# A change to a kernel

A Trainium2 kernel in Tile for eight cores. Each change is traced through the code before it is run; then its result is given, and at the end why.

## The inputs

From the reference program:

~~~python
kernel_name = 'mk_prb_d2_jaxref_r8_631ba5'
~~~

The reference program's inputs, by name, type and shape, before any split over the cores:

~~~text
L0_attn_x: bfloat16 [2, 1024, 128]
L0_attn_Wq: bfloat16 [128, 128]
L0_attn_bq: bfloat16 [128]
L0_attn_Wk: bfloat16 [128, 128]
L0_attn_bk: bfloat16 [128]
L0_attn_Wv: bfloat16 [128, 128]
L0_attn_bv: bfloat16 [128]
L0_attn_Wo: bfloat16 [128, 128]
L0_attn_bo: bfloat16 [128]
L0_ffn_Wr: bfloat16 [8, 128]
L0_ffn_W1: bfloat16 [8, 128, 512]
L0_ffn_b1: bfloat16 [8, 512]
L0_ffn_W2: bfloat16 [8, 512, 128]
L0_ffn_b2: bfloat16 [8, 128]
L1_attn_Wq: bfloat16 [1024, 128]
L1_attn_Wk: bfloat16 [256, 128]
L1_attn_Wv: bfloat16 [256, 128]
L1_attn_Wo: bfloat16 [128, 1024]
L1_ffn_W_in: bfloat16 [2040, 128]
L1_ffn_b_in: bfloat16 [2040]
L1_ffn_W_out: bfloat16 [128, 2040]
~~~

## The kernel

This version passes the check below. Parts that the changes do not touch are left out, as marked.

~~~python
import math
from contextlib import ExitStack
import numpy as np
from concourse import bass, mybir
F32 = mybir.dt.float32
BF = mybir.dt.bfloat16
I16 = mybir.dt.int16
U16 = mybir.dt.uint16
U8 = mybir.dt.uint8
A = mybir.AluOpType
AF = mybir.ActivationFunctionType
AX = mybir.AxisListType
ds = bass.ds
GRP = [list(range(8))]
HS = ("core_b", "hbm")
NCOUNT = 5
LIM0 = 80.0
LIM1 = 120.0
ASET = "natural_log_exp_and_others"
WAVES = [(7, 4), (6, 5), (3, 2), (1, 0)]
ACT_TILES = (2, 2, 4, 4)
VC = (0, 8, 16, 24)
ORDER = [
    ("F1",), ("A", 0), ("C", 0, 0), ("F2", 0), ("A", 1), ("F2", 1), ("C", 0, 1), ("R",), ("C", 0, 2), ("C", 1, 0), ("C", 0, 3), ("A", 2),
    ("C", 1, 1), ("C", 0, 4), ("F3", 0), ("C", 1, 2), ("X", 0), ("A", 3), ("C", 2, 0), ("C", 1, 3), ("P", 0), ("F3", 1), ("C", 2, 1),
    ("C", 1, 4), ("X", 1), ("C", 2, 2), ("P", 1), ("C", 2, 3), ("C", 3, 0), ("C", 2, 4), ("C", 3, 1),
    ("X", 2), ("C", 3, 2), ("GA",), ("P", 2), ("EA",), ("C", 3, 3), ("C", 3, 4), ("X", 3), ("GB",), ("P", 3), ("EB",),
]
CT = 60.0
BITS = 128.0 / math.log(2.0)
SHIFT = 40.0
# ... lines 32 to 45 left out
def _norm_ppf(p):
    lo, hi = -8.0, 8.0
    for _ in range(80):
        m = 0.5 * (lo + hi)
        if 0.5 * (1.0 + math.erf(m / math.sqrt(2.0))) < p:
            lo = m
        else:
            hi = m
    return 0.5 * (lo + hi)
def _tables():
    S, DH = 1024, 64
# ... lines 57 to 60 left out
    cs = np.stack([np.cos(emb2), np.sin(emb2)], 1).astype(np.float32)
    zt = np.zeros((128, 4, 4, 8), np.float32)
# ... lines 63 to 76 left out
def kernel(tc, ins, outs):
    nc = tc.nc
    V, S, G, T, SY = nc.vector, nc.scalar, nc.gpsimd, nc.tensor, nc.sync
# ... lines 80 to 85 left out
    with ExitStack() as st:
        cp = st.enter_context(tc.tile_pool(name="cp", bufs=1))
        ps0 = ExitStack()
        lp = ps0.enter_context(tc.tile_pool(name="lp", bufs=1))
        wk0 = ps0.enter_context(tc.tile_pool(name="wk0", bufs=2))
        ps = ps0.enter_context(tc.tile_pool(name="ps", bufs=1, space=bass.MemoryType.PSUM))
        def big(name="big"):
            return ps.tile([128, 1024], F32, name=name, tag="big", bufs=2)
        def cntp(name="cnt"):
            return ps.tile([128, 512], F32, name=name, tag="cnt", bufs=2)
        def tpp(name="tp"):
            return ps.tile([128, 8, 128], BF, name=name, tag="tp", bufs=1)
        def pvp(name="pv"):
            return ps.tile([128, 512], F32, name=name, tag="pv", bufs=1)
        man = ExitStack()
        after = None
# ... lines 102 to 107 left out
        xb = lp.tile([128, 8, 128], BF, name="xb")
        xo = lp.tile([128, 2, 128], BF, name="xo")
        SY.dma_start(out=xo[:], in_=x[0, ds(jj * 256, 256), :].rearrange("(n p) d -> p n d", p=128))
        SY.dma_start(out=xb[:], in_=x[0].rearrange("(n p) d -> p n d", p=128))
        wr = lp.tile([8, 128], BF, name="wr")
        S.dma_start(out=wr[:], in_=ins["L0_ffn_Wr"][:, :])
        b1 = lp.tile([8, 512], BF, name="b1")
        S.dma_start(out=b1[:], in_=ins["L0_ffn_b1"][:, :])
        wqkv = lp.tile([96, 128], BF, name="wqkv")
        S.dma_start(out=wqkv[0:32], in_=ins["L0_attn_Wq"][:, :])
        S.dma_start(out=wqkv[32:64], in_=ins["L0_attn_Wk"][:, :])
        S.dma_start(out=wqkv[64:96], in_=ins["L0_attn_Wv"][:, :])
        ident = cp.tile([128, 128], BF, name="ident")
        G.dma_start(out=ident[:], in_=id_d[:, :])
        tri = cp.tile([128, 128], BF, name="tri")
        G.dma_start(out=tri[:], in_=tri_d[:, :])
        w1 = lp.tile([128, 8, 512], BF, name="w1")
        w2 = lp.tile([128, 8, 4, 128], BF, name="w2")
        brow = lp.tile([1, 3, 128], BF, name="brow")
        V.memset(brow[:], 0.0)
        b2 = lp.tile([9, 128], BF, name="b2")
# ... lines 129 to 141 left out
        wo0 = lp.tile([128, 128], BF, name="wo0")
        SY.dma_start(out=wo0[:], in_=ins["L0_attn_Wo"][:, :])
        wq1 = lp.tile([128, 2, 128], BF, name="wq1")
        SY.dma_start(out=wq1[:], in_=ins["L1_attn_Wq"][:, :].rearrange("(c p) d -> p c d", p=128))
        wkv1 = lp.tile([128, 128], BF, name="wkv1")
        SY.dma_start(out=wkv1[0:64], in_=ins["L1_attn_Wk"][:, :])
        SY.dma_start(out=wkv1[64:128], in_=ins["L1_attn_Wv"][:, :])
        wo1 = lp.tile([128, 256], BF, name="wo1")
        SY.dma_start(out=wo1[:], in_=ins["L1_attn_Wo"][:, :])
        zt = cp.tile([128, 4, 4, 8], F32, name="zt")
        SY.dma_start(out=zt[:], in_=zt_d[:, :, :, :])
        win = lp.tile([128, 16, 128], BF, name="win")
        SY.dma_start(out=win[:, 0:15, :], in_=ins["L1_ffn_W_in"][0:1920, :].rearrange("(n p) d -> p n d", p=128))
        SY.dma_start(out=win[0:120, 15, :], in_=ins["L1_ffn_W_in"][1920:2040, :])
        wout = cp.tile([128, 2040], BF, name="wout")
        SY.dma_start(out=wout[:], in_=ins["L1_ffn_W_out"][:, :])
        ones = cp.tile([1, 128], BF, name="ones")
        V.memset(ones[:], 1.0)
        ones2 = cp.tile([2, 128], BF, name="ones2")
        V.memset(ones2[:], 1.0)
        onec = cp.tile([128, 1], BF, name="onec")
        V.memset(onec[:], 1.0)
        epsb = cp.tile([128, 1], F32, name="epsb")
        V.memset(epsb[:], 1e-5)
        shb = cp.tile([128, 1], F32, name="shb")
        V.memset(shb[:], -SHIFT)
        wpad = lp.tile([128, 2, 128], BF, name="wpad")
        V.memset(wpad[:], 0.0)
        vaug = lp.tile([128, 8, 4, 9], BF, name="vaug")
        V.memset(vaug[:], 1.0)
        cT = lp.tile([9, 256], BF, name="cT")
        V.memset(cT[:], 1.0)
        kTm = lp.tile([128, 4, 1024], BF, name="kTm")
        G.memset(kTm[:], 0.0)
        sel4 = lp.tile([128, 4], BF, name="sel4")
# ... lines 177 to 179 left out
        it128 = cp.tile([128, 8], F32, name="it128")
        for n in range(8):
            G.memset(it128[:, n : n + 1], 128.0 * n)
        sel2 = cp.tile([128, 2], BF, name="sel2")
# ... lines 184 to 186 left out
        gm = cp.tile([128, 8, 130], BF, name="gm")
        G.memset(gm[:], 0.0)
        negm = cp.tile([128, 128], BF, name="negm")
        G.tensor_scalar(negm[:], tri[:], -1.0, 3.0e30, A.add, A.mult)
        nbig = cp.tile([128, 128], BF, name="nbig")
        G.tensor_scalar(nbig[:], ident[:], -30720.0, None, A.mult)
        cs = cp.tile([128, 2, 1024], BF, name="cs")
        G.dma_start(out=cs[:], in_=cs_d[:, :, :])
        def ln_stats(srcs, n, tag):
            mv = cp.tile([128, n, 2], F32, name="mv" + tag)
            for k, s in enumerate(srcs):
                bs = wk0.tile([128, 6], F32, name="bs" + tag, tag="bs", bufs=4)
                V.bn_stats(bs[:], s)
                V.bn_aggr(mv[:, k, :], bs[:])
            rstd = cp.tile([128, n], F32, name="rstd" + tag)
            S.activation(rstd[:], mv[:, :, 1], AF.Ln, bias=epsb[:])
            S.activation(rstd[:], rstd[:], AF.Exp, scale=-0.5)
            return mv, rstd
        def hilo(dst_f, dst_hl, src, mv, rs):
            for k in range(2):
                V.tensor_scalar(dst_f[:, k, :], src[:, k, :], mv[:, k, 0:1], rs[:, k : k + 1], A.subtract, A.mult)
            V.tensor_copy(dst_hl[:, 0], dst_f[:])
            V.tensor_tensor(dst_hl[:, 1], dst_f[:], dst_hl[:, 0], A.subtract)
        def score_scale(qn, kn, base, limit, tpf, cntf, tag):
            mx = cp.tile([128, 2], BF, name="mx" + tag)
# ... lines 212 to 215 left out
            m1 = cp.tile([2, 1], F32, name="m1" + tag)
            V.tensor_reduce(m1[:], tp[0:2, 0, :], AX.X, A.max)
            dg = cp.tile([2, 2], BF, name="dg" + tag)
# ... lines 219 to 221 left out
            pr = cp.tile([128, 2], F32, name="pr" + tag)
            V.tensor_copy(pr[:], pb[:, 0:2])
            pq = cp.tile([128, 1], F32, name="pq" + tag)
            V.tensor_scalar(pq[:], pr[:, 0:1], pr[:, 1:2], 1e-12, A.mult, A.max)
            fl = cp.tile([128, 1], F32, name="fl" + tag)
            V.tensor_scalar(fl[:], pq[:], (limit / base) ** 2, None, A.is_gt)
            sc = cp.tile([128, 1], F32, name="sc" + tag)
# ... lines 229 to 231 left out
        xof = lp.tile([128, 2, 128], F32, name="xof")
        xohl = lp.tile([128, 2, 2, 128], BF, name="xohl")
        xoT = lp.tile([128, 2, 256], BF, name="xoT")
        wrT = lp.tile([128, 8], BF, name="wrT")
        comb = lp.tile([128, 2, 8], F32, name="comb")
        combb = lp.tile([128, 2, 8], BF, name="combb")
        b1T = lp.tile([128, 4, 8], F32, name="b1T")
        tp = tpp()
# ... lines 240 to 245 left out
        tp = tpp()
# ... lines 247 to 254 left out
        m8 = lp.tile([128, 2, 8], F32, name="m8")
        ex = lp.tile([128, 2, 8], F32, name="ex")
        mk = lp.tile([128, 2, 8], F32, name="mk")
        nm = lp.tile([128, 2], F32, name="nm")
        sm = lp.tile([128, 2], F32, name="sm")
# ... lines 260 to 269 left out
        tp = tpp()
# ... lines 271 to 274 left out
        mine = lp.tile([128, 256], BF, name="mine")
        mineb = lp.tile([128, 256], BF, name="mineb")
        yacc = lp.tile([128, 2, 128], F32, name="yacc")
        S.preload_act_table(AF.Gelu)
        def expert(e):
            ph = big("hT")
            for m in range(4):
                o = ph[:, 256 * m : 256 * m + 256]
                T.matmul(o, w1[:, e, 128 * m : 128 * m + 128], xoT[:, 0, :], start=True, stop=True)
            hT = wk0.tile([128, 4, 256], BF, name="hT", tag="hT")
            for m in range(4):
                S.activation(hT[:, m, :], ph[:, 256 * m : 256 * m + 256], AF.Gelu, bias=b1T[:, m, e : e + 1])
            return hT
# ... lines 288 to 308 left out
        xn = lp.tile([128, 8, 128], BF, name="xn")
        xnT = lp.tile([128, 1024], BF, name="xnT")
        wvT = lp.tile([128, 32], BF, name="wvT")
        qkT = lp.tile([128, 2, 1024], BF, name="qkT")
        bcol = lp.tile([128, 2], F32, name="bcol")
        bvb = lp.tile([128, 32], F32, name="bvb")
        qsq = lp.tile([128, 2, 1024], BF, name="qsq")
# ... lines 316 to 336 left out
        def prep_b(n, c):
            cl = slice(512 * c, 512 * c + 512)
            pq = pvp("pq")
            T.matmul(pq[:], wpad[:, n, :], xnT[:, cl], start=True, stop=True)
            V.tensor_scalar(qkT[:, n, cl], pq[:], bcol[:, n : n + 1], None, A.add)
            G.tensor_tensor(qsq[:, n, cl], qkT[:, n, cl], qkT[:, n, cl], A.mult)
            if n == 1:
                for h in range(4):
                    hp = slice(32 * h, 32 * h + 8)
                    V.tensor_copy(kTm[hp, h, cl], qkT[hp, 1, cl])
        def prep_c():
            pvv = pvp()
            for k in range(8):
                T.matmul(pvv[:, 32 * k : 32 * k + 32], xnT[:, 128 * k : 128 * k + 128], wvT[:], start=True, stop=True)
            V.tensor_tensor(
                vaug[:, :, :, 0:8],
                pvv[:, 0:256].rearrange("p (n h e) -> p n h e", h=4, e=8),
                bvb[:].rearrange("p (h e) -> p h e", e=8).unsqueeze(1).broadcast_to([128, 8, 4, 8]),
                A.add,
            )
        def prep_d():
            pn = pvp("pn")
            for n in range(2):
                for k in range(8):
                    T.matmul(
                        pn[:, 32 * n + 4 * k : 32 * n + 4 * k + 4], qsq[:, n, 128 * k : 128 * k + 128], sel4[:], start=True, stop=True
                    )
            return score_scale(pn[:, 0:32], pn[:, 32:64], 1.0 / math.sqrt(8.0), LIM0, tpp, pvp, "a")
        wo0T = cp.tile([128, 128], BF, name="wo0T")
        wq1T = cp.tile([128, 256], BF, name="wq1T")
        wq1R = cp.tile([128, 256], BF, name="wq1R")
        wk1T = cp.tile([128, 128], BF, name="wk1T")
        wk1R = cp.tile([128, 128], BF, name="wk1R")
        wv1T = cp.tile([128, 64], BF, name="wv1T")
        wo1T = cp.tile([128, 2, 128], BF, name="wo1T")
# ... lines 372 to 409 left out
        everym = lp.tile([128, 8, 256], BF, name="everym")
# ... lines 411 to 414 left out
        def norm0(h, pv):
            pvr = pv[:, 0:72].rearrange("p (i e) -> p i e", e=9)
            rec = wk0.tile([128, 8, 1], F32, name="rec0", tag="rec0")
            V.reciprocal(rec[:], pvr[:, :, 8:9])
            V.tensor_tensor(
                mineb[:].rearrange("p (i h e) -> p i h e", h=4, e=8)[:, :, h, :],
                pvr[:, :, 0:8],
                rec[:].broadcast_to([128, 8, 8]),
                A.mult,
            )
        def pv0(h, pts):
            pv = pvp()
            for i in range(8):
                for j in range(i + 1):
                    T.matmul(
                        pv[:, 9 * i : 9 * i + 9],
                        pts[j][:, 128 * (i - j) : 128 * (i - j) + 128],
                        vaug[:, j, h, :],
                        start=(j == 0),
                        stop=(j == i),
                    )
            norm0(h, pv)
        winT = cp.tile([128, 16, 128], BF, name="winT")
        woutT = cp.tile([128, 16, 128], BF, name="woutT")
        winTf = winT[:].rearrange("p a b -> p (a b)")
        winLo = cp.tile([128, 2040], BF, name="winLo")
# ... lines 441 to 453 left out
        def prep_wout():
            for c in range(2):
                tp = tpp()
                for k in range(8):
                    n = c * 8 + k
                    w = 120 if n == 15 else 128
                    T.transpose(tp[0:w, k, :], wout[:, 128 * n : 128 * n + w], ident[:])
                if c == 0:
                    V.tensor_copy(woutT[:, 0:8, :], tp[:])
                else:
                    V.tensor_copy(woutT[:, 8:15, :], tp[:, 0:7, :])
                    V.tensor_copy(woutT[0:120, 15, :], tp[0:120, 7, :])
        prev = None
        for h in range(4):
            pts = []
            for j in range(8):
# ... lines 470 to 482 left out
                pt = wk0.tile([128, n], BF, name="pt%d" % j, tag="pt%d" % j)
# ... lines 484 to 492 left out
        f0 = cp.tile([1, 1], mybir.dt.int32, name="f0")
        V.tensor_copy(f0[:], fl0[0:1, :])
        r0 = nc.values_load(f0[0:1, 0:1])
        with tc.If(r0 > 0, preferred_fallthrough_block=False):
            io = wk0.tile([128, 1024], I16, name="ios", tag="pt0")
            G.iota(io[:], [[1, 1024]], base=0, channel_multiplier=-1)
            with tc.For_i(0, 8, 1) as i:
                mb = wk0.tile([128, 1024], BF, name="mbs", tag="hT")
                V.tensor_scalar(mb[:], io[:], it128[:, ds(i, 1)], -3.0e30, A.is_gt, A.mult)
                pv = pvp("pvs")
                for h in range(4):
# ... lines 504 to 508 left out
                    nx = wk0.tile([128, 1], F32, name="nx", tag="nx")
                    V.tensor_reduce(nx[:], sp[:], AX.X, A.max)
                    V.tensor_scalar(nx[:], nx[:], -1.0 / math.sqrt(8.0), None, A.mult)
                    p = wk0.tile([128, 1024], BF, name="ps0", tag="pt0")
# ... lines 513 to 516 left out
                    pT = wk0.tile([128, 8, 128], BF, name="psT", tag="hT")
# ... lines 518 to 521 left out
                rec = wk0.tile([128, 4, 1], F32, name="recs", tag="recs")
# ... lines 523 to 529 left out
        every = lp.tile([128, 8, 256], BF, name="every")
# ... lines 531 to 534 left out
        moe4 = lp.tile([128, 4, 2, 128], BF, name="moe4")
        V.tensor_copy(moe4[:].rearrange("p r k d -> p r (k d)"), everym[:, ds(bb * 4, 4), :])
        att4 = lp.tile([128, 8, 4, 32], BF, name="att4")
# ... lines 538 to 541 left out
        attT = lp.tile([128, 8, 128], BF, name="attT")
        tp = tpp()
# ... lines 544 to 557 left out
        xn1 = lp.tile([128, 8, 128], BF, name="xn1")
        nb1 = lp.tile([128, 8], F32, name="nb1")
# ... lines 560 to 565 left out
        x1o = cp.tile([128, 2, 128], F32, name="x1o")
        V.tensor_copy(x1o[:], x1[:, ds(jj * 2, 2), :])
        mvo1 = cp.tile([128, 2, 2], F32, name="mvo1")
        rso1 = cp.tile([128, 2], F32, name="rso1")
        V.tensor_copy(mvo1[:], mv1[:, ds(jj * 2, 2), :])
        V.tensor_copy(rso1[:], rs1[:, ds(jj * 2, 2)])
        xn1T = cp.tile([128, 1024], BF, name="xn1T")
        tp = tpp()
# ... lines 574 to 577 left out
        l1 = st.enter_context(tc.tile_pool(name="l1", bufs=1))
        wk = st.enter_context(tc.tile_pool(name="wk", bufs=2))
        ps = st.enter_context(tc.tile_pool(name="ps1", bufs=1, space=bass.MemoryType.PSUM))
        def sps(name="s1"):
            return ps.tile([128, 512], F32, name=name, tag="s1", bufs=3)
        def cntp(name="cnt", par=0):
            return ps.tile([128, 512], F32, name=name, tag="cn%d" % (par % 2), bufs=1)
        def tpp(name="tp"):
            return ps.tile([128, 8, 128], BF, name=name, tag="tp1", bufs=1)
        def pvp(name="pv"):
            return ps.tile([128, 512], F32, name=name, tag="pv1", bufs=2)
        S.preload_act_table(AF.Silu)
        qT = l1.tile([128, 2, 1024], BF, name="qT")
        kT = l1.tile([128, 1024], BF, name="kT")
        xn1o = l1.tile([128, 2, 128], F32, name="xn1o")
        x1hl = l1.tile([128, 2, 2, 128], BF, name="x1hl")
        x1oT = l1.tile([128, 2, 256], BF, name="x1oT")
        acts = [l1.tile([128, 8, 255], BF, name="act%d" % k) for k in range(2)]
        hilo(xn1o, x1hl, x1o, mvo1, rso1)
        tp = tpp()
        for v in range(2):
            for k in range(2):
                T.transpose(tp[:, 2 * v + k, :], x1hl[:, v, k, :], ident[:])
        V.tensor_copy(x1oT[:].rearrange("p v t -> p (v t)"), tp[:, 0:4, :].rearrange("p a b -> p (a b)"))
        V.memset(x1oT[0:1, 1, :], 1.0)
        def ffn_1(n):
            k, n0 = n // 4, 510 * (n % 4)
            pf = pvp("ff")
            T.matmul(pf[:, 0:510], x1oT[:, 0, 128 * k : 128 * k + 128], winTf[:, n0 : n0 + 510], start=True, stop=False)
            T.matmul(pf[:, 0:510], x1oT[:, 1, 128 * k : 128 * k + 128], winLo[:, n0 : n0 + 510], start=False, stop=True)
            S.activation(acts[k][:].rearrange("p t n -> p (t n)")[:, n0 : n0 + 510], pf[:, 0:510], AF.Silu)
        sq1 = l1.tile([128, 3, 1024], BF, name="sq1")
        ffq = list(range(8))
        for m, (wa, wb, dst) in enumerate((
            (wk1T[:], wk1R[:], kT[:]),
            (wq1T[:, 0:128], wq1R[:, 0:128], qT[:, 0, :]),
            (wq1T[:, 128:256], wq1R[:, 128:256], qT[:, 1, :]),
        )):
            for c in range(2):
                cl = slice(512 * c, 512 * c + 512)
                parts = []
                for n, w in enumerate((wa, wb)):
                    p = sps("proj")
                    T.matmul(p[:], w, xn1T[:, cl], start=True, stop=True)
                    pe = wk.tile([128, 512], BF, name="ropee", tag="ropee", bufs=4)
                    S.copy(pe[:], p[:])
                    if n == 0:
                        G.tensor_tensor(sq1[:, m, cl], pe[:], pe[:], A.mult)
                    r = wk.tile([128, 512], BF, name="ropep", tag="ropep", bufs=4)
                    V.tensor_tensor(r[:], pe[:], cs[:, n, cl], A.mult)
                    parts.append(r)
                V.tensor_tensor(dst[:, cl], parts[0][:], parts[1][:], A.add)
                for _ in range((0, 1, 1, 2, 2, 2)[2 * m + c]):
                    ffn_1(ffq.pop(0))
        v1 = l1.tile([128, 8, 65], BF, name="v1")
        G.memset(v1[:], 1.0)
        pvv = cntp()
        for k in range(8):
            T.matmul(pvv[:, 64 * k : 64 * k + 64], xn1T[:, 128 * k : 128 * k + 128], wv1T[:], start=True, stop=True)
        V.tensor_copy(v1[:, :, 0:64], pvv[:].rearrange("p (n e) -> p n e", e=64))
        TT_ = l1.tile([128, 4, 2, 8], F32, name="TT_")
        TL_ = l1.tile([128, 4, 2, 8], F32, name="TL_")
        TH_ = l1.tile([128, 4, 2, 8], F32, name="TH_")
        def moments():
            ktok = l1.tile([128, 8, 129], BF, name="ktok")
            G.memset(ktok[:, :, 128:129], 8.0)
            tp = tpp()
            for k in range(8):
                T.transpose(tp[:, k, :], kT[:, 128 * k : 128 * k + 128], ident[:])
            V.tensor_copy(ktok[:, :, 0:128], tp[:])
            for i0, i1 in ((4, 8), (0, 4)):
# ... lines 649 to 653 left out
                for t in range(2):
                    hp = slice(64 * t, 64 * t + 64)
                    pgr = pg[hp, 0 : 65 * (i1 - i0)].rearrange("p (i e) -> p i e", e=65)
                    V.tensor_copy(gm[hp, i0:i1, 64 * t : 64 * t + 64], pgr[:, :, 0:64])
                    V.tensor_copy(gm[hp, i0:i1, 128 + t], pgr[:, :, 64])
            m2 = l1.tile([128, 4, 8], F32, name="m2")
            mu = l1.tile([128, 4, 8], F32, name="mu")
            mm = l1.tile([128, 4, 8], F32, name="mm")
            pm = pvp("pm")
            pmu = pm[:, 0:32].rearrange("p (w t) -> p w t", w=4)
            pm2 = pm[:, 32:64].rearrange("p (w t) -> p w t", w=4)
            for w in range(4):
                yt = cntp("yt", w)
                for g, i in enumerate(WAVES[w]):
                    T.matmul(
                        yt[:, 256 * g : 256 * g + 256], gm[:, i, 0:128], qT[:, :, 128 * i : 128 * i + 128], start=True, stop=True
                    )
                zz = wk.tile([128, 2, 2, 128], BF, name="zz", tag="zz")
                for g, i in enumerate(WAVES[w]):
# ... lines 673 to 678 left out
                for g, i in enumerate(WAVES[w]):
                    for u in range(2):
                        t0 = 4 * g + 2 * u
                        T.matmul(
                            pmu[:, w, t0 : t0 + 2], qT[:, u, 128 * i : 128 * i + 128], gm[:, i, 128:130],
                            start=True, stop=True, skip_group_check=True,
                        )
                        T.matmul(pm2[:, w, t0 : t0 + 2], zz[:, g, u, :], sel2[:], start=True, stop=True, skip_group_check=True)
            V.tensor_tensor(mu[:], pmu, zt[:, :, 2, :], A.mult)
            V.tensor_tensor(m2[:], pm2, zt[:, :, 2, :], A.mult)
            V.tensor_tensor(mm[:], mu[:], mu[:], A.mult)
            V.tensor_tensor(m2[:], m2[:], mm[:], A.subtract)
            V.tensor_scalar(m2[:], m2[:], 1e-12, None, A.max)
            S.activation(m2[:], m2[:], AF.Ln)
            S.activation(m2[:], m2[:], AF.Exp, scale=0.5)
            V.tensor_scalar(mu[:], mu[:], BITS, 16256.0 - 5.5 - SHIFT * BITS, A.mult, A.add)
            V.tensor_tensor(mm[:], m2[:], zt[:, :, 0, :], A.mult)
            V.tensor_tensor(TT_[:, :, 0, :], mm[:], mu[:], A.add)
            V.tensor_tensor(m2[:], m2[:], zt[:, :, 1, :], A.mult)
            V.tensor_tensor(TL_[:, :, 0, :], TT_[:, :, 0, :], m2[:], A.subtract)
            V.tensor_tensor(TH_[:, :, 0, :], TT_[:, :, 0, :], m2[:], A.add)
            G.memset(TL_[:, :, 1, :], CT + 42.0)
            G.memset(TH_[:, :, 1, :], CT - 42.0)
        def score_range():
            pn = cntp("pn", 1)
            for k in range(8):
                kc = slice(128 * k, 128 * k + 128)
                T.matmul(pn[:, 32 + k : 33 + k], sq1[0:64, 0, kc], sel2[0:64, 0:1], start=True, stop=True)
                for u in range(2):
                    T.matmul(pn[:, 4 * k + 2 * u : 4 * k + 2 * u + 2], sq1[:, 1 + u, kc], sel2[:], start=True, stop=True)
            return score_scale(pn[:, 0:32], pn[:, 32:40], 0.125, LIM1, tpp, pvp, "b")
        mone = l1.tile([128, 8], F32, name="mone")
        G.memset(mone[:], -1.0)
        UE = V
        iot = l1.tile([128, 9], F32, name="iot")
        for r in range(9):
            G.memset(iot[:, r : r + 1], float(r))
        viol = l1.tile([128, 36], F32, name="viol")
        G.memset(viol[:], 0.0)
        kT2 = l1.tile([128, 2, 1024], BF, name="kT2")
        G.memset(kT2[:], 0.0)
        for t in range(2):
            G.tensor_copy(kT2[64 * t : 64 * t + 64, t, :], kT[64 * t : 64 * t + 64, :])
        sA = l1.tile([128, 8, 128], BF, name="sA")
        sB = l1.tile([128, 2, 128], BF, name="sB")
        W = []
        for w in range(4):
            d = {}
            d["TL"], d["TH"], d["TT"] = TL_[:, w], TH_[:, w], TT_[:, w]
            d["cand"] = l1.tile([128, 8, 9], F32, name="cand%d" % w)
            G.memset(d["cand"][:, :, 0:1], 65536.0)
            d["thr"] = l1.tile([128, 8], F32, name="thr%d" % w)
            d["e"] = [
                l1.tile([128, 4, 128 * (i + 1)], BF, name="e%d" % i)
                for i in WAVES[w]
            ]
            W.append(d)
        def stage_a(w):
            d = W[w]
            for g, i in enumerate(WAVES[w]):
                N = 128 * (i + 1)
                e = d["e"][g]
                for h in range(4):
                    hb = 64 * (h % 2)
                    for c in range(0, N, 512):
                        wd = min(512, N - c)
                        last = c + wd == N
                        sp = sps("s1")
                        T.matmul(
                            sp[:, 0:wd],
                            qT[hb : hb + 64, h // 2, 128 * i : 128 * i + 128],
                            kT[hb : hb + 64, c : c + wd],
                            start=True,
                            stop=not last,
                            skip_group_check=True,
                        )
                        if last:
                            T.matmul(sp[:, wd - 128 : wd], negm[:], ident[:], start=False, stop=True, skip_group_check=True)
                        S.activation(e[:, h, c : c + wd], sp[:, 0:wd], AF.Exp, scale=0.125, bias=shb[:])
        def stage_c(w, it):
# ... lines 759 to 763 left out
            sgn = wk.tile([128, 4], F32, name="sgn", tag="sgn")
            bias = tt[:, 0, nd:8]
            if it == NCOUNT - 1:
                bt = wk.tile([128, 4], F32, name="bt", tag="bt")
                V.tensor_scalar(bt[:, 0:na], tt[:, 0, nd:8], 0.5, None, A.add)
                bias = bt[:, 0:na]
            for n in range(na):
                sg = wk.tile([128, 128 * (i + 1)], BF, name="sg", tag="sg%d" % (w % 2))
# ... lines 772 to 780 left out
            for t in range(nd):
                g, h = t // 4, t % 4
                N = 128 * (WAVES[w][g] + 1)
                mk = wk.tile([128, N], BF, name="mk1", tag="mk1%d" % (w % 2), bufs=4)
# ... lines 785 to 789 left out
            if it < NCOUNT - 1:
                up = wk.tile([128, 2, 8], U8, name="up", tag="up")
                V.tensor_scalar(up[:], tt[:, 1:2, :].broadcast_to([128, 2, 8]), 64.5, None, A.is_gt)
                dn = wk.tile([128, 2, 8], U8, name="dn", tag="dn")
# ... lines 794 to 796 left out
                dd = wk.tile([128, 2, 8], F32, name="dd", tag="dd")
                UE.tensor_tensor(dd[:], tl, th, A.subtract)
                ww = wk.tile([128, 8], F32, name="ww", tag="ww")
# ... lines 800 to 804 left out
                else:
                    rr = wk.tile([128, 8], F32, name="rr", tag="rr")
# ... lines 807 to 810 left out
                if it == NCOUNT - 2:
                    UE.tensor_scalar(ww[:], tt[:, 0, :], 0.5, 12582912.0, A.subtract, A.add)
                    UE.tensor_scalar(tt[:, 0, :], ww[:], 12582912.0, -10.0, A.subtract, A.max)
        def stage_x(w):
            d = W[w]
            tt, cand = d["TT"], d["cand"]
            v1_, v2_ = (wk.tile([128, 8], F32, name="vi%d" % n, tag="vi%d" % n) for n in range(2))
            G.tensor_scalar(v1_[:], tt[:, 1, :], CT, None, A.subtract)
            G.tensor_tensor(v1_[:], v1_[:], v1_[:], A.mult)
            G.tensor_scalar(v1_[:], v1_[:], 20.25, None, A.is_gt)
            G.tensor_scalar(v2_[:], tt[:, 0, :], 200.0, None, A.is_lt)
            G.tensor_tensor(v1_[:], v1_[:], v2_[:], A.add)
            G.tensor_scalar(v2_[:], zt[:, w, 3, :], -1.0, 1.0, A.mult, A.add)
            G.tensor_tensor(viol[:, VC[w] : VC[w] + 8], v1_[:], v2_[:], A.mult)
            if w == 3:
                mx0 = wk.tile([128, 4], F32, name="mx0", tag="mx0")
                V.tensor_reduce(mx0[:], d["e"][1][:].bitcast(I16), AX.X, A.max)
                V.tensor_scalar(viol[:, 32:36], mx0[:], 200.0, None, A.is_lt)
            for t in range(8):
                g, h = t // 4, t % 4
                N = 128 * (WAVES[w][g] + 1)
                y = wk.tile([128, N], I16, name="y", tag="y", bufs=4)
                (G if g == 1 and w < 3 else V).tensor_scalar(y[:], d["e"][g][:, h, :].bitcast(I16), tt[:, 0, t : t + 1], 1.0, A.subtract, A.subtract)
                V.max(cand[:, t, 1:9], y[:].bitcast(U16))
            rk = wk.tile([128, 8, 1], F32, name="rk", tag="rk")
            V.tensor_scalar(rk[:, :, 0], tt[:, 1, :], -1.0, 64.0, A.mult, A.add)
            oh = wk.tile([128, 8, 9], F32, name="oh", tag="oh")
            V.tensor_tensor(
                oh[:], iot[:].unsqueeze(1).broadcast_to([128, 8, 9]), rk[:].broadcast_to([128, 8, 9]), A.is_equal
            )
            V.tensor_tensor(oh[:], oh[:], cand[:], A.mult)
            pk = wk.tile([128, 8], F32, name="pk", tag="pk")
            V.tensor_reduce(pk[:], oh[:], AX.X, A.add)
            V.scalar_tensor_tensor(d["thr"][:], pk[:], 65535.0, tt[:, 0, :], A.subtract, A.add)
            V.tensor_scalar(d["thr"][:], d["thr"][:], 1.0, None, A.max)
        def row_out(po, copy, dst):
            por = po[:, 0:260].rearrange("p (h e) -> p h e", e=65)
            den = wk.tile([128, 4, 1], F32, name="den", tag="den")
            V.tensor_scalar(den[:], por[:, :, 64:65], 1e-37, None, A.max)
            rec = wk.tile([128, 4, 1], F32, name="rec1", tag="rec1")
            V.reciprocal(rec[:], den[:])
            o1 = wk.tile([128, 4, 64], BF, name="o1", tag="o1")
# ... lines 853 to 856 left out
            oT = wk.tile([128, 2, 128], BF, name="oT", tag="oT")
# ... lines 858 to 862 left out
        def stage_p(w):
            d = W[w]
            for g, i in enumerate(WAVES[w]):
                N = 128 * (i + 1)
                e = d["e"][g]
                drop = []
                for h in range(4):
                    mk = wk.tile([128, N], BF, name="mk2", tag="mk2", bufs=6)
                    V.tensor_scalar(mk[:], e[:, h, :].bitcast(I16), d["thr"][:, 4 * g + h : 4 * g + h + 1], None, A.is_lt)
                    drop.append(mk)
                po = pvp("po")
                for k in range(i + 1):
                    kc = slice(128 * k, 128 * k + 128)
                    sp = sps("sT")
                    for t in range(2):
                        T.matmul(
                            sp[:, 256 * t : 256 * t + 256], kT2[:, t, kc], qT[:, :, 128 * i : 128 * i + 128],
                            start=(t == 0), stop=False, skip_group_check=True,
                        )
                    for h in range(4):
                        c = 256 * (h % 2) + 128 * (h // 2)
                        T.matmul(sp[:, c : c + 128], drop[h][:, kc], nbig[:], start=False, stop=True, skip_group_check=True)
                    pT = wk.tile([128, 512], BF, name="pT", tag="pT", bufs=3)
                    S.activation(pT[:], sp[:], AF.Exp, scale=sc1[:], bias=shb[:])
                    for h in range(4):
                        c = 256 * (h % 2) + 128 * (h // 2)
                        T.matmul(
                            po[:, 65 * h : 65 * h + 65], pT[:, c : c + 128], v1[:, k, :],
                            start=(k == 0 and h == 0), stop=(k == i), skip_group_check=True,
                        )
                row_out(po, S.copy, sA[:, i - 2, :] if i > 1 else sB[:, i, :])
        def exact(i, io, dst):
            mb = wk.tile([128, 1024], BF, name="mbx", tag="mk2", bufs=6)
            V.tensor_scalar(mb[:], io[:], it128[:, ds(i, 1)], -3.0e30, A.is_gt, A.mult)
            po = pvp("po")
            for h in range(4):
                sf = wk.tile([128, 1024], F32, name="sf", tag="mt", bufs=1)
                sw = wk.tile([128, 1024], F32, name="sw", tag="aT", bufs=1)
                for c in (0, 512):
                    sp = sps("sx")
                    T.matmul(sp[:], qT[:, h // 2, ds(i * 128, 128)], kT2[:, h % 2, c : c + 512], start=True, stop=True)
                    V.tensor_tensor(sf[:, c : c + 512], sp[:], mb[:, c : c + 512], A.add)
                nx = wk.tile([128, 1], F32, name="nx1", tag="nx1")
                src = sf
                for r in range(8):
                    m8 = wk.tile([128, 8], F32, name="m8x", tag="m8x")
                    V.max(m8[:], src[:])
                    if r == 0:
                        V.tensor_scalar(nx[:], m8[:, 0:1], -0.125, None, A.mult)
                    if r < 7:
                        V.match_replace(sw[:], m8[:], src[:], -3.3e38)
                        src = sw
                p = wk.tile([128, 1024], BF, name="px", tag="y", bufs=4)
                S.activation(p[:], sf[:], AF.Exp, scale=0.125, bias=nx[:])
                mk = wk.tile([128, 1024], BF, name="mkx", tag="mk2", bufs=6)
                V.tensor_scalar(mk[:], sf[:], m8[:, 7:8], None, A.is_ge)
                V.tensor_tensor(p[:], p[:], mk[:], A.mult)
                tp = tpp()
                for k in range(8):
                    T.transpose(tp[:, k, :], p[:, 128 * k : 128 * k + 128], ident[:])
                pT = wk.tile([128, 8, 128], BF, name="pTx", tag="mk2", bufs=6)
                V.tensor_copy(pT[:], tp[:])
                for k in range(8):
                    T.matmul(po[:, 65 * h : 65 * h + 65], pT[:, k, :], v1[:, k, :], start=(k == 0), stop=(k == 7))
            row_out(po, V.tensor_copy, dst)
        def flags(cols):
            pf = pvp("pf")
            vb = wk.tile([128, 36], BF, name="vb", tag="vb")
            V.tensor_copy(vb[:, 0 : len(cols)], viol[:, cols[0] : cols[-1] + 1])
            T.matmul(pf[0:1, 0 : len(cols)], onec[:], vb[:, 0 : len(cols)], start=True, stop=True)
            fs = wk.tile([1, 1], F32, name="fs", tag="fs")
            V.tensor_reduce(fs[:], pf[0:1, 0 : len(cols)], AX.X, A.add)
            fi = wk.tile([1, 1], mybir.dt.int32, name="fi", tag="fi")
            V.tensor_tensor(fi[:], fs[:], fl1[0:1, :], A.add)
            return nc.values_load(fi[0:1, 0:1])
        def guard(rf, i0, n, dst):
            with tc.If(rf > 0, preferred_fallthrough_block=False):
                io = wk.tile([128, 1024], I16, name="iox", tag="y", bufs=4)
                G.iota(io[:], [[1, 1024]], base=0, channel_multiplier=-1)
                with tc.For_i(0, n, 1) as r:
                    exact(r + i0, io, dst[:, ds(r, 1), :].rearrange("p o d -> p (o d)"))
        def ffn_2(k):
            act = acts[k]
            dec = wk.tile([128, 8, 255], BF, name="dec", tag="dec", bufs=2)
            V.tensor_scalar(dec[:], act[:], 0.0, None, A.is_gt)
            mt = wk.tile([128, 8, 255], BF, name="mt", tag="mt", bufs=1)
            G.memset(mt[:, :, 0:1], 1.0)
            for d in range(7):
                p0, p1 = 2**d - 1, 2 ** (d + 1) - 1
                w = 2**d
                nxt = mt[:, :, p1 : p1 + 2 * w].rearrange("p t (n c) -> p t n c", c=2)
                G.tensor_tensor(nxt[:, :, :, 1], mt[:, :, p0 : p0 + w], dec[:, :, p0 : p0 + w], A.mult)
                G.tensor_tensor(nxt[:, :, :, 0], mt[:, :, p0 : p0 + w], nxt[:, :, :, 1], A.subtract)
            G.tensor_tensor(act[:], act[:], mt[:], A.mult)
        def ffn_3(k):
            actf = acts[k][:].rearrange("p t n -> p (t n)")
            aT = wk.tile([128, 16, 128], BF, name="aT", tag="aT", bufs=1)
# ... lines 960 to 975 left out
        gA = l1.tile([128, 8, 1024], BF, name="gA")
        gB = l1.tile([128, 8, 256], BF, name="gB")
        def exch(dst, src):
            with tc.collective(replica_groups=GRP, shared_outs=[dst[:]], sems=1) as cc:
                (recv,) = cc.sems
                inc = cc.remote_dma_broadcast_einops(
                    dst[:], src[:].rearrange("p k d -> p (k d)"), remote_sem=recv, repeat="R p f -> S p R f"
                )
                cc.wait_inc(recv, inc, acquire=[dst[:]])
        out = outs[0]
        def finish(src, off, blocks):
            n = len(blocks)
            for b in range(2):
# ... lines 989 to 1003 left out
                fin = wk.tile([128, n, 128], BF, name="fin", tag="fin%d" % n, bufs=2)
# ... lines 1005 to 1011 left out
        for step in ORDER:
# ... lines 1013 to 1015 left out
            elif fn == "C":
                stage_c(*args)
            elif fn == "X":
                stage_x(*args)
            elif fn == "P":
                stage_p(*args)
            elif fn == "F1":
                after = S.preload_act_table_set(ASET)
                moments()
                man.close()
                queue.enter_context(tc.issue_after(after.ins))
            elif fn == "R":
                sc1, fl1 = score_range()
            elif fn == "F2":
                ffn_2(*args)
            elif fn == "F3":
# ... lines 1032 to 1047 left out
~~~

## The check

Each version is built for the chip and then run in the instruction-level simulator with its race detector on. The run must end, and the outputs must be finite and agree with the reference within bounds. A version can fail by a data race, a semaphore race, a deadlock, NaN or inf, wrong values, a read of memory that it has not written, or a refusal by the build. The simulator fills memory that was never written with NaN and refuses most reads of bytes that still belong to an earlier tile. Tile gives a tile its slot at its first write; tiles of one tag take their slots in the order in which the code first writes them, while other ready work may be reordered; a deadlock over slots is found when the kernel is built.

## Change 1, to the kernel above

~~~diff
--- before.py
+++ after.py
@@ -21,9 +21,11 @@
 ACT_TILES = (2, 2, 4, 4)
 VC = (0, 8, 16, 24)
 ORDER = [
-    ("F1",), ("A", 0), ("C", 0, 0), ("F2", 0), ("A", 1), ("F2", 1), ("C", 0, 1), ("R",), ("C", 0, 2), ("C", 1, 0), ("C", 0, 3), ("A", 2),
-    ("C", 1, 1), ("C", 0, 4), ("F3", 0), ("C", 1, 2), ("X", 0), ("A", 3), ("C", 2, 0), ("C", 1, 3), ("P", 0), ("F3", 1), ("C", 2, 1),
-    ("C", 1, 4), ("X", 1), ("C", 2, 2), ("P", 1), ("C", 2, 3), ("C", 3, 0), ("C", 2, 4), ("C", 3, 1),
+    ("K", 0, 0), ("K", 0, 1), ("G",), ("K", 1, 1), ("K", 2, 1), ("A", 0, (0,)), ("M", 0), ("A", 0, (1,)),
+    ("K", 1, 0), ("K", 2, 0), ("A", 1, (0,)), ("C", 0, 0), ("A", 1, (1,)), ("M", 2), ("V",), ("C", 1, 0), ("C", 0, 1), ("A", 2),
+    ("C", 1, 1), ("C", 0, 2), ("R",), ("A", 3), ("F0",), ("C", 1, 2), ("C", 0, 3), ("C", 2, 0), ("C", 1, 3), ("F1",),
+    ("C", 0, 4), ("C", 2, 1), ("F2", 0), ("C", 1, 4), ("F2", 1), ("X", 0), ("C", 2, 2), ("P", 0), ("X", 1), ("C", 2, 3), ("C", 3, 0),
+    ("P", 1), ("F3", 0), ("F3", 1), ("C", 2, 4), ("C", 3, 1),
     ("X", 2), ("C", 3, 2), ("GA",), ("P", 2), ("EA",), ("C", 3, 3), ("C", 3, 4), ("X", 3), ("GB",), ("P", 3), ("EB",),
 ]
 CT = 60.0
@@ -586,20 +588,12 @@
             return ps.tile([128, 8, 128], BF, name=name, tag="tp1", bufs=1)
         def pvp(name="pv"):
             return ps.tile([128, 512], F32, name=name, tag="pv1", bufs=2)
-        S.preload_act_table(AF.Silu)
         qT = l1.tile([128, 2, 1024], BF, name="qT")
         kT = l1.tile([128, 1024], BF, name="kT")
         xn1o = l1.tile([128, 2, 128], F32, name="xn1o")
         x1hl = l1.tile([128, 2, 2, 128], BF, name="x1hl")
         x1oT = l1.tile([128, 2, 256], BF, name="x1oT")
         acts = [l1.tile([128, 8, 255], BF, name="act%d" % k) for k in range(2)]
-        hilo(xn1o, x1hl, x1o, mvo1, rso1)
-        tp = tpp()
-        for v in range(2):
-            for k in range(2):
-                T.transpose(tp[:, 2 * v + k, :], x1hl[:, v, k, :], ident[:])
-        V.tensor_copy(x1oT[:].rearrange("p v t -> p (v t)"), tp[:, 0:4, :].rearrange("p a b -> p (a b)"))
-        V.memset(x1oT[0:1, 1, :], 1.0)
         def ffn_1(n):
             k, n0 = n // 4, 510 * (n % 4)
             pf = pvp("ff")
@@ -607,38 +601,39 @@
             T.matmul(pf[:, 0:510], x1oT[:, 1, 128 * k : 128 * k + 128], winLo[:, n0 : n0 + 510], start=False, stop=True)
             S.activation(acts[k][:].rearrange("p t n -> p (t n)")[:, n0 : n0 + 510], pf[:, 0:510], AF.Silu)
         sq1 = l1.tile([128, 3, 1024], BF, name="sq1")
-        ffq = list(range(8))
-        for m, (wa, wb, dst) in enumerate((
+        projs = (
             (wk1T[:], wk1R[:], kT[:]),
             (wq1T[:, 0:128], wq1R[:, 0:128], qT[:, 0, :]),
             (wq1T[:, 128:256], wq1R[:, 128:256], qT[:, 1, :]),
-        )):
-            for c in range(2):
-                cl = slice(512 * c, 512 * c + 512)
-                parts = []
-                for n, w in enumerate((wa, wb)):
-                    p = sps("proj")
-                    T.matmul(p[:], w, xn1T[:, cl], start=True, stop=True)
-                    pe = wk.tile([128, 512], BF, name="ropee", tag="ropee", bufs=4)
-                    S.copy(pe[:], p[:])
-                    if n == 0:
-                        G.tensor_tensor(sq1[:, m, cl], pe[:], pe[:], A.mult)
-                    r = wk.tile([128, 512], BF, name="ropep", tag="ropep", bufs=4)
-                    V.tensor_tensor(r[:], pe[:], cs[:, n, cl], A.mult)
-                    parts.append(r)
-                V.tensor_tensor(dst[:, cl], parts[0][:], parts[1][:], A.add)
-                for _ in range((0, 1, 1, 2, 2, 2)[2 * m + c]):
-                    ffn_1(ffq.pop(0))
+        )
+        def proj(m, c):
+            wa, wb, dst = projs[m]
+            cl = slice(512 * c, 512 * c + 512)
+            parts = []
+            for n, w in enumerate((wa, wb)):
+                p = sps("proj")
+                T.matmul(p[:], w, xn1T[:, cl], start=True, stop=True)
+                pe = wk.tile([128, 512], BF, name="ropee", tag="ropee", bufs=4)
+                S.copy(pe[:], p[:])
+                if n == 0:
+                    G.tensor_tensor(sq1[:, m, cl], pe[:], pe[:], A.mult)
+                r = wk.tile([128, 512], BF, name="ropep", tag="ropep", bufs=4)
+                V.tensor_tensor(r[:], pe[:], cs[:, n, cl], A.mult)
+                parts.append(r)
+            V.tensor_tensor(dst[:, cl], parts[0][:], parts[1][:], A.add)
         v1 = l1.tile([128, 8, 65], BF, name="v1")
         G.memset(v1[:], 1.0)
-        pvv = cntp()
-        for k in range(8):
-            T.matmul(pvv[:, 64 * k : 64 * k + 64], xn1T[:, 128 * k : 128 * k + 128], wv1T[:], start=True, stop=True)
-        V.tensor_copy(v1[:, :, 0:64], pvv[:].rearrange("p (n e) -> p n e", e=64))
+        def proj_v():
+            pvv = cntp()
+            for k in range(8):
+                T.matmul(pvv[:, 64 * k : 64 * k + 64], xn1T[:, 128 * k : 128 * k + 128], wv1T[:], start=True, stop=True)
+            V.tensor_copy(v1[:, :, 0:64], pvv[:].rearrange("p (n e) -> p n e", e=64))
         TT_ = l1.tile([128, 4, 2, 8], F32, name="TT_")
         TL_ = l1.tile([128, 4, 2, 8], F32, name="TL_")
         TH_ = l1.tile([128, 4, 2, 8], F32, name="TH_")
-        def moments():
+        G.memset(TL_[:, :, 1, :], CT + 42.0)
+        G.memset(TH_[:, :, 1, :], CT - 42.0)
+        def gram():
             ktok = l1.tile([128, 8, 129], BF, name="ktok")
             G.memset(ktok[:, :, 128:129], 8.0)
             tp = tpp()
@@ -656,27 +651,28 @@
                     pgr = pg[hp, 0 : 65 * (i1 - i0)].rearrange("p (i e) -> p i e", e=65)
                     V.tensor_copy(gm[hp, i0:i1, 64 * t : 64 * t + 64], pgr[:, :, 0:64])
                     V.tensor_copy(gm[hp, i0:i1, 128 + t], pgr[:, :, 64])
-            m2 = l1.tile([128, 4, 8], F32, name="m2")
-            mu = l1.tile([128, 4, 8], F32, name="mu")
-            mm = l1.tile([128, 4, 8], F32, name="mm")
+        def moments(w0):
+            ws = slice(w0, w0 + 2)
+            m2, mu, mm = (wk.tile([128, 2, 8], F32, name=n, tag=n) for n in ("m2", "mu", "mm"))
             pm = pvp("pm")
-            pmu = pm[:, 0:32].rearrange("p (w t) -> p w t", w=4)
-            pm2 = pm[:, 32:64].rearrange("p (w t) -> p w t", w=4)
-            for w in range(4):
+            pmu = pm[:, 0:16].rearrange("p (w t) -> p w t", w=2)
+            pm2 = pm[:, 16:32].rearrange("p (w t) -> p w t", w=2)
+            for w in range(2):
+                blocks = WAVES[w0 + w]
                 yt = cntp("yt", w)
-                for g, i in enumerate(WAVES[w]):
+                for g, i in enumerate(blocks):
                     T.matmul(
                         yt[:, 256 * g : 256 * g + 256], gm[:, i, 0:128], qT[:, :, 128 * i : 128 * i + 128], start=True, stop=True
                     )
                 zz = wk.tile([128, 2, 2, 128], BF, name="zz", tag="zz")
-                for g, i in enumerate(WAVES[w]):
+                for g, i in enumerate(blocks):
                     V.tensor_tensor(
                         zz[:, g],
                         yt[:, 256 * g : 256 * g + 256].rearrange("p (u q) -> p u q", u=2),
                         qT[:, :, 128 * i : 128 * i + 128],
                         A.mult,
                     )
-                for g, i in enumerate(WAVES[w]):
+                for g, i in enumerate(blocks):
                     for u in range(2):
                         t0 = 4 * g + 2 * u
                         T.matmul(
@@ -684,21 +680,19 @@
                             start=True, stop=True, skip_group_check=True,
                         )
                         T.matmul(pm2[:, w, t0 : t0 + 2], zz[:, g, u, :], sel2[:], start=True, stop=True, skip_group_check=True)
-            V.tensor_tensor(mu[:], pmu, zt[:, :, 2, :], A.mult)
-            V.tensor_tensor(m2[:], pm2, zt[:, :, 2, :], A.mult)
+            V.tensor_tensor(mu[:], pmu, zt[:, ws, 2, :], A.mult)
+            V.tensor_tensor(m2[:], pm2, zt[:, ws, 2, :], A.mult)
             V.tensor_tensor(mm[:], mu[:], mu[:], A.mult)
             V.tensor_tensor(m2[:], m2[:], mm[:], A.subtract)
             V.tensor_scalar(m2[:], m2[:], 1e-12, None, A.max)
             S.activation(m2[:], m2[:], AF.Ln)
             S.activation(m2[:], m2[:], AF.Exp, scale=0.5)
             V.tensor_scalar(mu[:], mu[:], BITS, 16256.0 - 5.5 - SHIFT * BITS, A.mult, A.add)
-            V.tensor_tensor(mm[:], m2[:], zt[:, :, 0, :], A.mult)
-            V.tensor_tensor(TT_[:, :, 0, :], mm[:], mu[:], A.add)
-            V.tensor_tensor(m2[:], m2[:], zt[:, :, 1, :], A.mult)
-            V.tensor_tensor(TL_[:, :, 0, :], TT_[:, :, 0, :], m2[:], A.subtract)
-            V.tensor_tensor(TH_[:, :, 0, :], TT_[:, :, 0, :], m2[:], A.add)
-            G.memset(TL_[:, :, 1, :], CT + 42.0)
-            G.memset(TH_[:, :, 1, :], CT - 42.0)
+            V.tensor_tensor(mm[:], m2[:], zt[:, ws, 0, :], A.mult)
+            V.tensor_tensor(TT_[:, ws, 0, :], mm[:], mu[:], A.add)
+            V.tensor_tensor(m2[:], m2[:], zt[:, ws, 1, :], A.mult)
+            V.tensor_tensor(TL_[:, ws, 0, :], TT_[:, ws, 0, :], m2[:], A.subtract)
+            V.tensor_tensor(TH_[:, ws, 0, :], TT_[:, ws, 0, :], m2[:], A.add)
         def score_range():
             pn = cntp("pn", 1)
             for k in range(8):
@@ -733,9 +727,10 @@
                 for i in WAVES[w]
             ]
             W.append(d)
-        def stage_a(w):
+        def stage_a(w, groups=(0, 1)):
             d = W[w]
-            for g, i in enumerate(WAVES[w]):
+            for g in groups:
+                i = WAVES[w][g]
                 N = 128 * (i + 1)
                 e = d["e"][g]
                 for h in range(4):
@@ -814,6 +809,8 @@
         def stage_x(w):
             d = W[w]
             tt, cand = d["TT"], d["cand"]
+            yb = wk.tile([128, 4], F32, name="yb", tag="yb")
+            V.tensor_scalar(yb[:], tt[:, 0, 4:8], -1.0, -1.0, A.mult, A.add)
             v1_, v2_ = (wk.tile([128, 8], F32, name="vi%d" % n, tag="vi%d" % n) for n in range(2))
             G.tensor_scalar(v1_[:], tt[:, 1, :], CT, None, A.subtract)
             G.tensor_tensor(v1_[:], v1_[:], v1_[:], A.mult)
@@ -830,7 +827,11 @@
                 g, h = t // 4, t % 4
                 N = 128 * (WAVES[w][g] + 1)
                 y = wk.tile([128, N], I16, name="y", tag="y", bufs=4)
-                (G if g == 1 and w < 3 else V).tensor_scalar(y[:], d["e"][g][:, h, :].bitcast(I16), tt[:, 0, t : t + 1], 1.0, A.subtract, A.subtract)
+                src = d["e"][g][:, h, :].bitcast(I16)
+                if g == 1:
+                    S.activation(y[:], src, AF.Identity, bias=yb[:, h : h + 1])
+                else:
+                    V.tensor_scalar(y[:], src, tt[:, 0, t : t + 1], 1.0, A.subtract, A.subtract)
                 V.max(cand[:, t, 1:9], y[:].bitcast(U16))
             rk = wk.tile([128, 8, 1], F32, name="rk", tag="rk")
             V.tensor_scalar(rk[:, :, 0], tt[:, 1, :], -1.0, 64.0, A.mult, A.add)
@@ -941,6 +942,14 @@
                 G.iota(io[:], [[1, 1024]], base=0, channel_multiplier=-1)
                 with tc.For_i(0, n, 1) as r:
                     exact(r + i0, io, dst[:, ds(r, 1), :].rearrange("p o d -> p (o d)"))
+        def ffn_0():
+            hilo(xn1o, x1hl, x1o, mvo1, rso1)
+            tp = tpp()
+            for v in range(2):
+                for k in range(2):
+                    T.transpose(tp[:, 2 * v + k, :], x1hl[:, v, k, :], ident[:])
+            V.tensor_copy(x1oT[:].rearrange("p v t -> p (v t)"), tp[:, 0:4, :].rearrange("p a b -> p (a b)"))
+            V.memset(x1oT[0:1, 1, :], 1.0)
         def ffn_2(k):
             act = acts[k]
             dec = wk.tile([128, 8, 255], BF, name="dec", tag="dec", bufs=2)
@@ -1019,9 +1028,21 @@
                 stage_x(*args)
             elif fn == "P":
                 stage_p(*args)
+            elif fn == "K":
+                proj(*args)
+            elif fn == "V":
+                proj_v()
+            elif fn == "G":
+                gram()
+            elif fn == "M":
+                moments(*args)
+            elif fn == "F0":
+                ffn_0()
             elif fn == "F1":
+                S.preload_act_table(AF.Silu)
+                for n in range(8):
+                    ffn_1(n)
                 after = S.preload_act_table_set(ASET)
-                moments()
                 man.close()
                 queue.enter_context(tc.issue_after(after.ins))
             elif fn == "R":
~~~

### Trace

1. Hunks in order.
- ORDER: adds K, G, M, V and F0 steps, splits A for waves 0 and 1, and moves R, F1, F2, X, P and F3.
- Head of layer 1: the Silu preload, `hilo`, four transposes and the `x1oT` writes leave straight-line code (tag tp1, one slot).
- Projection: the loop over m and c becomes `proj(m, c)`; it touches s1, ropee, ropep, sq1, kT and qT. The ffn_1 calls leave it.
- `pvv` becomes `proj_v()` (tag cn0). The constant halves of TL_ and TH_ are set at once. `gram()` is split from `moments`.
- `moments(w0)` handles two waves; m2, mu and mm move to wk; pm uses columns 0:32.
- `stage_a` takes `groups`.
- `stage_x` adds `yb` and computes group 1 on the Scalar engine.
- `ffn_0()` is defined, and the dispatcher gains K, V, G, M and F0, with F1 rewritten.

2. Do the split projections precede their readers in the step list? K(0,0) and K(0,1) write kT[:, 0:512] and kT[:, 512:1024]. `G` then transposes all eight blocks of kT. K(1,1) and K(2,1) write qT[:, 0, 512:1024] and qT[:, 1, 512:1024]. A 0 group 0 has i = 7 and reads qT columns 896:1024 and kT 0:1024. M 0 takes WAVES[0] and WAVES[1], which are blocks 7, 4, 6, 5, all in columns 512:1024. K(1,0) and K(2,0) fill columns 0:512 before M 2, whose blocks are 3, 2, 1, 0. R reads sq1 after all six K steps. Inside the ORDER loop these reads have earlier writers.

3. Does any straight-line code outside that loop still read what K now writes? Before the change, kT was written by the loop over m and c, directly after `sq1`, in straight-line code. Now the only write is `V.tensor_tensor(dst[:, cl], parts[0][:], parts[1][:], A.add)` inside `def proj`, which runs only when `elif fn == "K": proj(*args)` is reached. The loop `for step in ORDER` comes after the definitions of gA, gB, exch and finish. Between those places stands
`kT2 = l1.tile([128, 2, 1024], BF, name="kT2")`, `G.memset(kT2[:], 0.0)`, and
`for t in range(2): G.tensor_copy(kT2[64 * t : 64 * t + 64, t, :], kT[64 * t : 64 * t + 64, :])`.
These lines are at the body level of the kernel, not inside a function.

4. Could the diff have moved the kT2 lines unseen? The hunk at -684,21 +680,19 ends at old line 704 and new line 698. The next begins at old 733 and new 727. The offset is -6 at both ends, so everything between is unchanged, kT2 included. No omitted range falls there either: the marked omissions nearest are 673 to 678 and 759 to 763. The copies therefore remain ahead of the ORDER loop.

5. Trace of the copies. At t = 0 GpSimd reads kT[0:64, 0:1024], at t = 1 kT[64:128, 0:1024]. No instruction has written kT at that point in program order; `kT = l1.tile(...)` only names it, and the slot comes at the first write. Dependencies follow the order of accesses, so the K writes are later writes that would have to follow these reads; nothing can make the copies follow the K writes. The read meets either bytes without a slot, bytes left by an earlier tile, or NaN-filled memory. A reordering by the scheduler does not cure it. Finding: a read of never-written memory, on every schedule.

6. Would the result be used? `stage_p` multiplies with `kT2[:, t, kc]` and `exact` reads kT2 too, and no later line refills it. The bad read stands first, and NaN or wrong scores could only follow it.

7. Other straight-line readers of moved values: v1's memset writes its own tile, and `V.tensor_copy(v1[:, :, 0:64], ...)` is in `proj_v`, step V, ahead of the first P. TL_, TH_ and TT_ are only sliced when W is built. x1oT is written by F0 and read by ffn_1 under F1, later. These close.

8. `moments`: m2, mu and mm are [128, 2, 8] in wk with two slots, 64 bytes each, and `zt[:, ws, 2, :]` has the same shape [128, 2, 8]. pm uses 16 + 16 fp32 columns, within one bank. M 0 precedes C 0 0 and C 1 0; M 2 precedes C 2 0. stage_c is partly left out, so its further reads are not judged. TL_[:, :, 1, :] is now set before W, and moments writes only index 0, so no overwrite occurs.

9. `stage_x`: yb = -tt - 1, so Identity with that bias gives e - tt - 1, which equals the former subtract, subtract form. yb is [128, 4] fp32 and `yb[:, h : h + 1]` is [128, 1] for h 0 to 3; tt columns 4:8 are group 1. The Trainium skill gives ACTIVATE as func(scale * in + bias) with fp32 internal arithmetic and a per-partition bias, and names identity among cheap functions. Both operands are in SBUF. No fault is seen here.

10. F1 now issues the Silu preload, eight ffn_1 calls using pv1 with two slots in turn, and then the table-set preload. n = 0 writes acts[0] columns 0:510, n = 3 columns 1530:2040, n = 7 the same of acts[1]. F2 0 and F2 1 follow. The lines that set up `man` and `queue` are left out. Wave 0's Exp work in `stage_a` precedes Silu, an order that affects loads only by the printed lines.

11. Weighing. The only fault found is certain: the kT2 copies come before kT's first write, whatever the schedule. Poisoned scores in stage_p come after it. A builder that objects to a tile read without a slot would be reporting the same unwritten read. The forecast is a failure by a read of kT before anything has written it.

Verdict before the run: it reads memory that it has not written, or goes out of bounds (chance of passing: 3 in 100).

### Result

The version read memory that it had not written, or went out of bounds.

~~~text
concourse.bass_interp.WorkerFailure: Worker process crashed during simulation: 1 (exit code 1), 2 (exit code 1), 3 (exit code 1), 4 (exit code 1), 5 (exit code 1), 6 (exit code 1), 7 (exit code 1), 8 (exit code 1)
Worker 1 raised RuntimeError: Attempt to read data for sbuf tensor kT_1244 (id: 175) accessed memory that's potentially conflicting with
- w1_132 (line 126, id: 13)
(The other workers' errors are in this exception's `raised`, and on stderr.)
~~~

## Trying a fix

Step 5 found it: `kT_1244` is read by the straight-line `kT2` copies before any K step writes `kT`, so its bytes still belong to `w1_132`. The copies need both K 0 steps before them and P after; step G supplies that point.

~~~diff
--- before.py
+++ after.py
@@ -712,6 +712,4 @@
         kT2 = l1.tile([128, 2, 1024], BF, name="kT2")
         G.memset(kT2[:], 0.0)
-        for t in range(2):
-            G.tensor_copy(kT2[64 * t : 64 * t + 64, t, :], kT[64 * t : 64 * t + 64, :])
         sA = l1.tile([128, 8, 128], BF, name="sA")
         sB = l1.tile([128, 2, 128], BF, name="sB")
@@ -1034,4 +1032,6 @@
                 proj_v()
             elif fn == "G":
+                for t in range(2):
+                    G.tensor_copy(kT2[64 * t : 64 * t + 64, t, :], kT[64 * t : 64 * t + 64, :])
                 gram()
             elif fn == "M":
~~~

K 0 0 and K 0 1 fill all 1024 columns of `kT` before G, and the memset of `kT2` still precedes the loop, so the copies read written data and the first P finds them done. No tile or slot is added. The remaining risk is a fault hidden until now: the Scalar form of `y`, the later Silu preload, or the left-out lines around `man` and `queue`. A pass is the likelier result. Chance of passing: 83 in 100.

The patched version passed the check.

The pass confirms that the `kT2` copies were the fault and that nothing behind them fails in the simulator; it was not run on a chip. The patch cures the order and keeps the whole change. In the code the copies stand before `gram()`, which itself does not need them. Placing them anywhere after `("K", 0, 1)` and before `("P", 0)` would also do, by the printed code.

## Why change 1 failed

Dependencies follow the traced program order, so a read traced ahead of every write of its tile cannot wait for a later one. The rule comes from the code's order; the message confirms it. Before the change the straight-line projection loop wrote `kT` ahead of the `kT2` lines.

On a chip, by the code, `kT2` would be filled with bytes that are not the keys, and `stage_p` multiplies by it. No chip run exists.

The trace in hindsight. The forecast was right. Steps 3 to 5 decided it, and the hunk offset of -6 on both sides recounts correctly. Step 10 says that the lines that set up `man` are left out, but `man = ExitStack()` is printed; the verdict does not rest on it. Of the alternatives in step 5 (no slot, an earlier tile's bytes, NaN filling), the message settles the second. Step 6 rightly ranks wrong scores after the read. The patched version settles the doubts closed in steps 7 to 10 for the simulator only; it keeps the changed `moments`, the Scalar Identity in `stage_x` and the new `F1`. Steps 8 and 10 set aside parts left out, those of `stage_c`, the setup of `queue` and the rest of the setup of `man`.

To carry over. When straight-line writes of a tile move into a function that a later step list calls, check each remaining straight-line reader of that tile, including copies in unchanged lines between the hunks, against the places of the calls: the reader must be traced after every call that writes the values it is meant to read, here both `("K", 0, 0)` and `("K", 0, 1)`.
